# A change to a kernel

A Trainium2 kernel in raw Bass. Each change is traced through the code before it is run; then its result is given, and at the end why.

## The kernel

This version passes the check below. Parts that the changes do not touch are left out, as marked.

~~~python
from contextlib import ExitStack
import numpy as np
import concourse.bass as bass
from concourse import mybir
F32 = mybir.dt.float32
I32 = mybir.dt.int32
BF16 = mybir.dt.bfloat16
ALU = mybir.AluOpType
ACT = mybir.ActivationFunctionType
AX = mybir.AxisListType
P = 128
DEPTH = 4
TPG = 4
TPU = 2
class Chain:
    def __init__(self, eng, sem):
        self.eng, self.sem, self.n, self.i, self.per = eng, sem, 0, None, 0
    def value(self):
        return self.n if self.i is None else self.i * self.per + (self.n - self.start * self.per)
    def link(self, ins):
        ins.then_inc(self.sem, 1)
        self.n += 1
        self.eng.wait_ge(self.sem, self.value())
    def enter(self, i, per, start=0):
        self.i, self.per, self.at, self.start = i, per, self.n, start
# ... lines 26 to 28 left out
def build(nc, a, out):
    N, D = a["x"].shape
    E = a["src"].shape[0]
    NT = -(-N // P)
# ... lines 33 to 35 left out
    H, _, O = a["L0_gnn_Ws"].shape
    R = a["L1_gnn_rel_emb"].shape[0]
    NE, _, FH = a["L0_ffn_w1"].shape
    FF = a["L1_ffn_w1"].shape[1]
    KD = D // P
    UNIT = TPU * P
    UNITS = (E + NT * (UNIT - 1)) // UNIT
    GROUPS = -(-UNITS * TPU // TPG)
    GROUPS = -(-GROUPS // DEPTH) * DEPTH
    ST = GROUPS * TPG
    UNITS = ST // TPU
    MT = (2 * N + NE * (P - 1)) // P
# ... lines 48 to 52 left out
    CH = 5
    NCH = NT // CH
# ... lines 55 to 63 left out
    expert_out = dram("expert_out", (MT * P, D), F32)
    score_d = dram("score_d", (NT * P, 1), F32)
    def sb(name, shape, dt=F32, c=ctx):
        return c.enter_context(nc.sbuf_tensor(name, shape, dt))
    def ps(name, shape, c):
        return c.enter_context(nc.psum_tensor(name, shape, F32))
    phase_sems = []
    def sem(name):
        phase_sems.append(nc.alloc_semaphore(name=name))
        return phase_sems[-1]
# ... lines 74 to 77 left out
    X = sb("X", [P, NT, D])
# ... lines 79 to 91 left out
    before = sb("before", [P, P])
    padrow = sb("padrow", [P, NT])
    eps = sb("eps", [P, 1])
    sixes = sb("sixes", [P, NT, 6])
    norm_of = sb("norm_of", [P, 4, NT])
    turn = {e: ctx.enter_context(nc.semaphore(f"turn_{e}")) for e in ("pool", "dve", "act", "sp")}
    def hold(eng, name):
        eng.sem_inc(turn[name], 1)
    def ring(G, depth):
        assert G % depth == 0
        def pipeline(eng, ahead, behind, step):
            for s in range(-ahead, depth):
                step(s, None)
            with eng.Fori(1, G // depth - 1) as q:
                for r in range(depth):
                    step(None, (q, r))
            for s in range(G - depth, G + behind):
                step(s, None)
        def locate(s, dyn, shift):
            if dyn is None:
                g = s + shift
                return None if g < 0 or g >= G else (g, g // depth, g % depth)
            q, r = dyn
            return q * depth + (r + shift), q + (r + shift) // depth, (r + shift) % depth
        def back(eng, s, g, n, per=1, extra=0):
# ... lines 117 to 138 stand in the diff
            mean, gap, var, inv = (norm_of[:, j, at] for j in range(4))
            even_mean, even_var, odd_mean, odd_var = (sixes[:, at, j] for j in (1, 2, 4, 5))
            link(v.tensor_tensor(mean, even_mean, odd_mean, ALU.add))
            link(v.tensor_scalar(mean, mean, 0.5, None, ALU.mult))
            link(v.tensor_tensor(gap, even_mean, odd_mean, ALU.subtract))
            link(v.tensor_tensor(gap, gap, gap, ALU.mult))
            link(v.tensor_tensor(var, even_var, odd_var, ALU.add))
            v.scalar_tensor_tensor(var, gap, D / 4.0, var, ALU.mult, ALU.add).then_inc(self.spread, 1)
            dve.wait_ge(self.std, i + 1)
            hold(dve, "dve")
            link(v.reciprocal(inv, var))
        def scalar_std(self, act, i, t0, n):
            act.wait_ge(self.spread, i + 1)
            hold(act, "act")
            var = norm_of[:, 2, bass.ds(t0, n)]
            nc.scalar.activation(var, var, ACT.Sqrt, bias=eps[:, :], scale=1.0 / D).then_inc(self.std, 1)
        def normalised(self, dst, t):
            return nc.vector.tensor_scalar(dst, X[:, bass.ds(t, 1), :].rearrange("p a d -> p (a d)"),
                                           norm_of[:, 0, bass.ds(t, 1)], norm_of[:, 3, bass.ds(t, 1)],
                                           ALU.subtract, ALU.mult)
        def norm(self, dve, at):
# ... lines 160 to 172 stand in the diff
            ins.then_inc(self.turned, 1)
        def copy(self, act, at):
            t, q, r = at
            act.wait_ge(self.turned, t + 1)
            self.back(act, self.product, t, CH)
            nc.scalar.activation(self.xT[:, r, :, :],
                                 self.psT[:, r % 2, 0:D].rearrange("p (a b) -> p a b", a=KD),
                                 ACT.Copy).then_inc(self.copied, 1)
# ... lines 181 to 189 stand in the diff
            def step(s, dyn):
                nxt, now = (self.locate(s, dyn, d) for d in (1, 0))
                if nxt is not None:
                    self.transposes(pe, nxt)
                if now is not None:
                    self.products(pe, now, weight)
            self.pipeline(pe, 1, 0, step)
        def run_act(self, act):
            self.scalar_std(act, 0, 0, NT)
            self.pipeline(act, 0, 0, lambda s, dyn: self.copy(act, self.locate(s, dyn, 0)))
        def run_dve(self, dve, use):
            def step(s, dyn):
                soon, now = (self.locate(s, dyn, d) for d in (2, 0))
                if soon is not None:
                    self.norm(dve, soon)
                if now is not None:
                    dve.wait_ge(self.product, now[0] + 1)
                    use(now)
            self.pipeline(dve, 2, 0, step)
    class Sort:
        def __init__(self, tag, c, rows, cols, buckets, unit, units, oh=None, run=None, psum=None):
            self.rows, self.cols, self.B, self.unit, self.units = rows, cols, buckets, unit, units
            self.oh = oh if oh is not None else sb(tag + "_oh", [rows, buckets, cols], c=c)
            self.run = run if run is not None else sb(tag + "_run", [rows, buckets, cols], c=c)
            self.tot = sb(tag + "_tot", [rows, buckets], c=c)
            self.small = sb(tag + "_small", [P, 8, buckets], c=c)
            self.smalli = sb(tag + "_smalli", [P, 2, buckets], I32, c=c)
            self.ucount = sb(tag + "_ucount", [P, units], c=c)
            self.psum = psum if psum is not None else ps(tag + "_ps", [P, 512], c)
            self.totals, self.sums = sem(tag + "_totals"), sem(tag + "_sums")
# ... lines 220 to 224 left out
        def vector(self, dve, link, bucket, tile_of_unit, where, parts, placed):
# ... lines 226 to 228 left out
            flat = "p b c -> p (b c)"
# ... lines 230 to 301 left out
    with ExitStack() as c:
# ... lines 303 to 318 left out
        chain = sem("chain1")
        records0 = scatter_sems("rec0")
        dn = Dense("ln0", c, W0)
        after = big[0][:, :, :].rearrange("p t e -> p (t e)")
# ... lines 323 to 327 left out
        def carve(at, shape, dt=F32):
# ... lines 329 to 333 left out
        relpick, at = carve(0, (5 * REL_STEP, R))
        col_hot, at = carve(at, (5, ST), BF16)
        row_hot, at = carve(at, (5, P), BF16)
        row_part, at = carve(at, (5, 6, P), BF16)
# ... lines 338 to 350 left out
        wloaded, wready, fready, fstored = sem("wloaded"), sem("wready"), sem("fready"), [sem(f"fst{r}") for r in range(CH)]
        ppipeline, plocate, pback = ring(PE_COLS, 5)
        assert XREL0 - REL_STEP * PE_COLS <= 5 * REL_STEP
        with nc.Block() as block:
            @block.sync
            def _(sp):
                flat = "(p c) -> p c"
                sp.dma_start(raw[:, 0, :], a["src"].rearrange(flat, p=EP)).then_inc(loaded, 16)
                sp.dma_start(raw[:, 1, :], a["dst"].rearrange(flat, p=EP)).then_inc(loaded, 16)
                sp.dma_start(raw[:, 2, :], a["edge_type_200"].rearrange(flat, p=EP)).then_inc(loaded, 16)
                sp.dma_start(elem[:, :], a["edge_weight"].rearrange(flat, p=EP)).then_inc(loaded, 16)
# ... lines 362 to 364 left out
                sp.dma_start(X[0:LAST, NT - 1, :], a["x"][(NT - 1) * P:N, :]).then_inc(xloaded, 16)
                for j in range(KD):
                    sp.dma_start(wcat[:, j, 0:D].rearrange("p (h o) -> p h o", h=H),
                                 a["L0_gnn_Ws"][:, j * P:(j + 1) * P, :].rearrange("h p o -> p h o"))\
                        .then_inc(wloaded, 16)
                sp.dma_start(awb[:, :, :].rearrange("p h o -> p (h o)"),
                             a["L0_gnn_aw"].rearrange("h o -> (h o)").partition_broadcast(P)).then_inc(wloaded, 16)
                sp.dma_start(biasrow[:, 0:D],
                             a["L0_gnn_bs"].rearrange("h o -> (h o)").partition_broadcast(P)).then_inc(wloaded, 16)
# ... lines 374 to 391 left out
            def _(pool):
# ... lines 393 to 417 left out
            def _(dve):
# ... lines 419 to 421 left out
                v.memset(X[:, NT - 1, :], 0.0).then_inc(zeroed, 1)
                dve.wait_ge(consts, 12)
                dve.wait_ge(loaded, 64)
                def place(l):
# ... lines 426 to 436 left out
                    def slots(lo, hi):
# ... lines 438 to 440 left out
                        link(v.scalar_tensor_tensor(slot[l][:, lo:hi], ts[:, 1, lo:hi], float(ST), ts[:, 2, lo:hi],
                                                    ALU.mult, ALU.add))
# ... lines 443 to 449 left out
                dve.wait_ge(wloaded, 16 * (KD + 2))
                for part, off in ((1, 0), (0, H)):
                    aw = awb[:, :, part * O:(part + 1) * O]
                    for j in range(KD):
                        link(v.tensor_tensor(awprod[:, :, :], wcat[:, j, 0:D].rearrange("p (h o) -> p h o", h=H),
                                             aw, ALU.mult))
                        link(v.tensor_reduce(wcat[:, j, D + off:D + off + H], awprod[:, :, :], AX.X, ALU.add))
                    link(v.tensor_tensor(awprod[:, :, :], biasrow[:, 0:D].rearrange("p (h o) -> p h o", h=H),
                                         aw, ALU.mult))
# ... lines 459 to 465 stand in the diff
                    if not isinstance(t, int) or t >= CH:
                        dve.wait_ge(fstored[r], q * 16)
                    v.tensor_tensor(frow[:, r, :], dn.psF[:, r % 2, 0:W0], biasrow[:, :], ALU.add)\
                        .then_inc(fready, 1)
                    dve.wait_ge(fready, t + 1)
                    dve.sem_inc(dn.used, 1)
                dn.run_dve(dve, features)
                place(1)
                dve.wait_ge(rel_loaded, 64)
                link(v.tensor_tensor(w3r[:, :, :], w3r[:, :, :],
                                     arow.unsqueeze(1).to_broadcast([P, 3 * KD, 3 * D]), ALU.mult))
                link(v.tensor_reduce(wcol[:, :], w3r[:, :, :], AX.X, ALU.add))
                for j in range(KD):
                    link(v.tensor_scalar(relwb[:, j, :], ones[:, :], wcol[:, 2 * KD + j:2 * KD + j + 1], None,
                                         ALU.mult))
                dve.wait_ge(rel_t, 1)
                v.tensor_copy(relT[:, :, :], dn.psT[:, 0, 0:KD * R].rearrange("p (j r) -> p j r", j=KD))\
# ... lines 483 to 517 left out
            def _(act):
                dn.run_act(act)
                def scale(s, dyn):
                    t, q, r = plocate(s, dyn, 0)
                    act.wait_ge(marked, t * 2 + 2)
                    pback(act, put, t, 5)
                    hold(act, "act")
                    for f in range(6):
                        ins = nc.scalar.activation(row_part[:, r, f, :], row_hot[:, r, :], ACT.Copy,
                                                   scale=pieces[:, f, bass.ds(t, 1)])
                    ins.then_inc(scaled, 1)
                ppipeline(act, 0, 0, scale)
                act.wait_ge(put, PE_COLS)
                nc.scalar.activation(by_pe[:, :, :], psP[:, :, 0:ST], ACT.Copy).then_inc(put_copied, 1)
                act.wait_ge(put_copied, 1)
            @block.tensor
            def _(pe):
# ... lines 535 to 561 left out
    def edge_phase(l, c, table, width, accw, acc, rec, own_off, own_n, heads, post):
# ... lines 563 to 569 left out
        psT = ps(tag + "psT", [P, 2, 512], c)
# ... lines 571 to 574 left out
        S = {n: sem(tag + n) for n in names}
        fetched = [sem(tag + f"rows_landed{r}") for r in range(DEPTH)]
        ownland = [sem(tag + f"own_landed{r}") for r in range(DEPTH)]
        chain = sem(tag + "chain")
        pipeline, locate, back = ring(GROUPS, DEPTH)
        with nc.Block() as block:
            @block.sync
            def _(sp):
# ... lines 583 to 586 left out
                def step(s, dyn):
                    at = locate(s, dyn, 0)
                    if at is None:
                        return
                    g, q, r = at
                    back(sp, S["own_e"], g, DEPTH)
                    hold(sp, "sp")
                    for j in range(2):
                        t = sp.value_load(unit_tile[l][0:1, bass.ds(g * 2 + j, 1)], min_val=0, max_val=NT - 1)
                        sp.dma_start(ownv[:, r, j, :], table[bass.ds(t * P, P), own_off:own_off + own_n])\
                            .then_inc(ownland[r], 16)
                pipeline(sp, 0, 0, step)
            @block.gpsimd
            def _(pool):
                def step(s, dyn):
                    at = locate(s, dyn, 0)
                    if at is None:
                        return
                    g, q, r = at
                    back(pool, S["summed"], g, DEPTH)
                    pool.wait_ge(S["gidx_ready"], g + 1)
                    hold(pool, "pool")
                    for t in range(TPG):
                        pool.indirect_dma_start(
                            out=rows[:, r, t, 0:width], out_offset=None, in_=table,
                            in_offset=bass.IndirectOffsetOnAxis(ap=gidx[:, r, t:t + 1], axis=0))\
                            .then_inc(fetched[r], 16)
                pipeline(pool, 0, 0, step)
            @block.vector
            def _(dve):
# ... lines 617 to 637 left out
                def add(at, tiles, j):
# ... lines 639 to 641 left out
                    if not (isinstance(g, int) and g == 0 and j == 0):
                        dve.wait_ge(S["added"], g * 2 + j)
                    d = acc[:, bass.ds(tiles[j], 1), :].rearrange("p a w -> p (a w)")
                    v.tensor_tensor(d, d, psO[:, 2 * (r % 2) + j, 0:accw], ALU.add).then_inc(S["added"], 1)
                def step(s, dyn):
                    nxt, now, last = (locate(s, dyn, d) for d in (2, 0, -2))
# ... lines 648 to 664 left out
            def _(act):
# ... lines 666 to 673 left out
                def step(s, dyn):
                    soon, nxt, now = (locate(s, dyn, d) for d in (3, 1, 0))
                    if now is not None:
                        post["exp"](act, now, rows, sc, S)
                    if nxt is not None:
                        g, q, r = nxt
                        act.wait_ge(S["turned"], g + 1)
                        back(act, S["own_e"], g, 2)
                        nc.scalar.activation(ohT[:, r % 2, :, :].rearrange("p t n -> p (t n)"), psT[:, r % 2, :],
                                             ACT.Copy).then_inc(S["ohT_ready"], 1)
                    if soon is not None:
                        indices(soon)
                    if now is not None and post.get("scale"):
                        post["scale"](act, now, oh, S)
                pipeline(act, 3, 0, step)
            @block.tensor
            def _(pe):
                def step(s, dyn):
                    nxt, now, last = (locate(s, dyn, d) for d in (1, 0, -1))
# ... lines 693 to 718 left out
    with ExitStack() as c2:
        acc0 = sb("acc0", [P, NT, A0], c=c2)
        with ExitStack() as c:
# ... lines 722 to 757 left out
            def l0_clamp(dve, v, at, rows, psA, sc, S, fetched):
# ... lines 759 to 761 left out
                v.tensor_scalar(s, s, -1.0 / 20.0, 0.0, ALU.mult, ALU.min).then_inc(S["score"], 1)
# ... lines 763 to 775 left out
        with ExitStack() as c:
# ... lines 777 to 789 left out
            chain = sem("chain3")
# ... lines 791 to 794 left out
            with nc.Block() as block:
                @block.sync
                def _(sp):
                    sp.dma_start(gw[:, :, :], a["L0_ffn_gate_w"].rearrange("(j p) e -> p j e", p=P)).then_inc(gloaded, 16)
                    sp.dma_start(gb[:, :], a["L0_ffn_gate_b"].partition_broadcast(P)).then_inc(gloaded, 16)
                    sp.wait_ge(zset, 1)
                    rest = expert_in.rearrange("(p s) d -> p s d", p=P)
                    for s0 in range(0, MT, 8):
                        n = min(8, MT - s0)
                        sp.dma_start(rest[:, s0:s0 + n, :], zero[:, 0:n, :]).then_inc(zfilled, 16)
                @block.gpsimd
                def _(pool):
# ... lines 807 to 812 left out
                    for j in range(2):
                        for t in range(NT):
                            n = LAST if t == NT - 1 else P
                            at = j * NT + t
                            pool.indirect_dma_start(
                                out=expert_in,
                                out_offset=bass.IndirectOffsetOnAxis(ap=tokslot[0:n, at:at + 1], axis=0),
# ... lines 820 to 822 left out
                def _(dve):
                    v = nc.vector
                    ch = Chain(dve, chain)
# ... lines 826 to 828 left out
                    link(v.reciprocal(w, w))
                    for h in range(H):
                        f = acc0[:, :, h * O:(h + 1) * O]
# ... lines 832 to 838 stand in the diff
                        v.tensor_tensor(prob[:, bass.ds(t, 1), :].rearrange("p a e -> p (a e)"),
                                        dn.psF[:, r % 2, 0:NE], gb[:, :], ALU.add).then_inc(dn.used, 1)
                        dn.normalised(XN[:, bass.ds(t, 1), :].rearrange("p a d -> p (a d)"), t).then_inc(kept_rows, 1)
                    dn.run_dve(dve, logits)
                    dve.wait_ge(kept_rows, NT)
                    dve.wait_ge(dn.used, NT)
# ... lines 845 to 848 left out
                    link(v.tensor_reduce(col[:, 0, :], prob[:, :, :], AX.X, ALU.max))
                    v.tensor_tensor(prob[:, :, :], prob[:, :, :], over(col[:, 0, :]), ALU.subtract).then_inc(shifted, 1)
                    dve.wait_ge(exped, 1)
                    link(v.tensor_reduce(col[:, 1, :], prob[:, :, :], AX.X, ALU.add))
                    link(v.reciprocal(col[:, 2, :], col[:, 1, :]))
                    link(v.tensor_tensor(prob[:, :, :], prob[:, :, :], over(col[:, 2, :]), ALU.mult))
                    for j in range(2):
                        link(v.tensor_reduce(col[:, 3 + j, :], prob[:, :, :], AX.X, ALU.max))
                        link(v.tensor_tensor(pick[:, :, :], prob[:, :, :], over(col[:, 3 + j, :]), ALU.is_equal))
                        link(v.tensor_tensor(pick[:, :, :], pick[:, :, :],
                                             srt.small[:, 7, 0:NE].unsqueeze(1).to_broadcast(full), ALU.mult)
                             if j else v.tensor_scalar(srt.small[:, 7, 0:NE], iota[:, 0:NE], -1.0, float(NE),
                                                       ALU.mult, ALU.add))
                        if j == 0:
                            link(v.tensor_tensor(pick[:, :, :], pick[:, :, :],
                                                 srt.small[:, 7, 0:NE].unsqueeze(1).to_broadcast(full), ALU.mult))
                        link(v.tensor_reduce(keys[:, j, :], pick[:, :, :], AX.X, ALU.max))
# ... lines 866 to 881 left out
                def _(act):
                    dn.run_act(act)
                    act.wait_ge(shifted, 1)
                    nc.scalar.activation(prob[:, :, :], prob[:, :, :], ACT.Exp).then_inc(exped, 1)
                @block.tensor
                def _(pe):
                    pe.wait_ge(gloaded, 32)
                    dn.run_pe(pe, gw)
                    srt.tensor(pe)
            end_phase()
            with ExitStack() as cc:
# ... lines 893 to 911 left out
                pipeline, locate, back = ring(MT, DEPTH)
                with nc.Block() as block:
                    @block.sync
                    def _(sp):
                        def step(s, dyn):
                            t, q, r = locate(s, dyn, 0)
                            back(sp, S["turned"], t, DEPTH)
                            sp.dma_start(xs[:, r, :], expert_in[bass.ds(t * P, P), :]).then_inc(xland[r], 16)
                            back(sp, S["y"], t, DEPTH)
                            hold(sp, "sp")
                            e = sp.value_load(texp[0:1, bass.ds(t, 1)], min_val=0, max_val=NE - 1)
                            for w, d in ((w1s, a["L0_ffn_w1"]), (w2s, a["L0_ffn_w2"]), (w3s, a["L0_ffn_w3"])):
                                sp.dma_start(w[:, r, :, :], d[bass.ds(e, 1), :, :]
                                             .rearrange("e (j p) n -> p (e j) n", p=P)).then_inc(wland[r], 16)
                        pipeline(sp, 0, 0, step)
                    @block.gpsimd
                    def _(pool):
                        scatter_records(pool, 1, records1[0], 1, 3)
                        pool.wait_ge(rel_scored, XREL_STEPS)
                        scatter_records(pool, 1, records1[1], 3, TURNS)
                        for r in range(DEPTH):
                            pool.wait_ge(ystored[r], 16 * (MT // DEPTH))
                    @block.vector
                    def _(dve):
                        v = nc.vector
                        def step(s, dyn, relations=False):
# ... lines 938 to 971 left out
                    def _(act):
                        def step(s, dyn):
                            nxt, now, last = (locate(s, dyn, d) for d in (1, 0, -1))
                            if nxt is not None:
# ... lines 976 to 978 left out
                                nc.scalar.activation(xsT[:, r % 2, :, :], psX[:, r % 2, 0:D].rearrange("p (a b) -> p a b", a=KD),
                                                     ACT.Copy).then_inc(S["xsT_ready"], 1)
# ... lines 981 to 985 left out
                            if last is not None:
                                t, q, r = last
                                act.wait_ge(S["y_copied"], t + 1)
                                act.dma_start(expert_out[bass.ds(t * P, P), :], ys[:, r, :]).then_inc(ystored[r], 16)
                        pipeline(act, 1, 1, step)
                    @block.tensor
                    def _(pe):
                        def step(s, dyn):
                            nxt, now, last = (locate(s, dyn, d) for d in (1, 0, -1))
                            if nxt is not None:
                                t, q, r = nxt
                                pe.wait_ge(xland[r], q * 16 + 16)
                                back(pe, S["xsT_ready"], t, 2)
# ... lines 999 to 1002 left out
                            if now is not None:
# ... lines 1004 to 1006 left out
                                for w, p_, name, freed in ((w1s, psH1, "h1", "gated"), (w2s, psH2, "h2", "hidden")):
                                    back(pe, S[freed], t, 2)
# ... lines 1009 to 1013 left out
                            if last is not None:
                                t, q, r = last
                                pe.wait_ge(S["hidden"], t + 1)
                                back(pe, S["y_copied"], t, 2)
# ... lines 1018 to 1020 left out
                                ins.then_inc(S["y"], 1)
                        pipeline(pe, 1, 1, step)
                end_phase()
# ... lines 1024 to 1029 stand in the diff
                dn = Dense("ln2", cc, W1)
# ... lines 1031 to 1037 stand in the diff
                fready, fstored = sem("f4_ready"), [sem(f"f4st{r}") for r in range(CH)]
                moment_steps = sem("moment_steps")
                with nc.Block() as block:
                    @block.sync
# ... lines 1042 to 1047 stand in the diff
                            sp.dma_start(table1[bass.ds(t * P, P), :], frow[:, r, :]).then_inc(fstored[r], 16)
                        dn.pipeline(sp, 0, 0, store)
                        for r in range(CH):
                            sp.wait_ge(fstored[r], 16 * NCH)
                    @block.gpsimd
                    def _(pool):
                        for i in range(NCH + 1):
                            for j in range(2 if i < NCH else 0):
# ... lines 1056 to 1062 stand in the diff
                                pool.wait_ge(token_land[(i - 1) % 2], 32 * CH * ((i + 1) // 2))
                                pool.sem_inc(token_have, 1)
                    @block.vector
                    def _(dve):
                        v = nc.vector
                        ch = Chain(dve, chain)
                        link = ch.link
                        dve.wait_ge(wloaded, 16)
                        for j in range(KD):
                            for e in range(2):
                                link(v.tensor_copy(wn[:, j, D + e:D + e + 1], wcol[:, e * KD + j:e * KD + j + 1]))
# ... lines 1074 to 1076 left out
                        link(v.tensor_copy(relW[0:R - P, 1, :], psR[0:R - P, D:2 * D]))
                        def mix(i):
                            dve.wait_ge(token_have, i + 1)
                            for j in range(2):
# ... lines 1081 to 1094 stand in the diff
                                steps[0] += 1
                                ins.then_inc(moment_steps, 1)
                                dve.wait_ge(moment_steps, i * dn.LINKS + steps[0])
                            dn.moments(dve, link, i, i * CH, CH)
                            assert steps[0] == dn.LINKS
                        def step(s, dyn):
                            soon = dn.locate(s, dyn, 2)
                            if soon is not None:
                                if soon[2] == 0:
                                    moments(soon[1])
                                dn.norm(dve, soon)
                        dn.pipeline(dve, 2, -2, step)
                    @block.scalar
                    def _(act):
                        def step(s, dyn):
                            now, last = (dn.locate(s, dyn, d) for d in (0, -1))
                            if now is not None:
# ... lines 1112 to 1114 left out
                                dn.copy(act, now)
                            if last is not None:
                                t, q, r = last
                                act.wait_ge(dn.product, t + 1)
                                if not isinstance(t, int) or t >= CH:
                                    act.wait_ge(fstored[r], q * 16)
                                nc.scalar.activation(frow[:, r, :], dn.psF[:, r % 2, 0:W1], ACT.Copy)\
# ... lines 1122 to 1127 stand in the diff
                        pe.wait_ge(wloaded, 16)
                        for b, n in ((0, P), (1, R - P)):
                            for j in range(KD):
                                ins = pe.matmul(psR[0:n, b * D:(b + 1) * D], relT[:, j, b * P:b * P + n],
# ... lines 1132 to 1138 stand in the diff
            def l1_onehots(v, at, rows, S):
                g, q, r = at
                v.tensor_tensor(rows[:, r, :, W1:A1], rec[:, bass.ds(g * TPG, TPG), 2:3].to_broadcast([P, TPG, R]),
# ... lines 1142 to 1154 left out
            def l1_leak(dve, v, at, rows, psA, sc, S, fetched):
# ... lines 1156 to 1158 left out
                v.scalar_tensor_tensor(s, s, 0.01, s, ALU.mult, ALU.max).then_inc(S["score"], 1)
# ... lines 1160 to 1163 left out
            def l1_scale(act, at, oh, S):
# ... lines 1165 to 1168 left out
                for t in range(TPG):
                    ins = nc.scalar.activation(oh[:, r, t, :], oh[:, r, t, :], ACT.Copy,
# ... lines 1171 to 1178 left out
            def l1_share(dve, v, at, rows, sc, S):
                g, q, r = at
                dve.wait_ge(tail, g * 2 + 1)
                v.tensor_tensor(inverse[:, r % 2, :], sc[:, r % 2, :, 0], inverse[:, r % 2, :], ALU.mult)\
                    .then_inc(tail, 1)
            edge_phase(1, c, table1, W1, A1, acc1, rec, D, 2, 1,
# ... lines 1185 to 1208 stand in the diff
                    link = Chain(dve, chain).link
# ... lines 1210 to 1279 stand in the diff
        Z = sb("Z", [P, NT, D], c=c)
        zT = sb("zT", [P, KD, NT * P], c=c)
        wrc = sb("wrc", [P, KD, 1], c=c)
# ... lines 1283 to 1295 left out
        psHid = ps("f_psH", [P, 2, 512], c)
        psY = ps("f_psY", [P, 2, 512], c)
        xland, wloaded, chain, rowland, kept_rows = (sem(n) for n in ("w6_xl", "w6_loaded", "chain6", "rowland", "kept_rows6"))
# ... lines 1299 to 1304 left out
        YF = sb("YF", [P, NT, D], c=c)
        with nc.Block() as block:
            @block.sync
            def _(sp):
                with nc.allow_non_contiguous_dma(reason="one small vector, row j * 128 + p to partition p"):
                    sp.dma_start(wrc[:, :, :], a["L1_ffn_wr"].rearrange("(j p) o -> p j o", p=P)).then_inc(wloaded, 16)
                sp.dma_start(brc[:, :], a["L1_ffn_br"].partition_broadcast(P)).then_inc(wloaded, 16)
# ... lines 1312 to 1316 left out
                sp.wait_ge(dn.used, NT)
# ... lines 1318 to 1321 left out
                with sp.Fori(0, NCH - 1) as i:
                    sp.wait_ge(final, i + 1)
                    sp.dma_start(out[bass.ds(i * (CH * P), CH * P), :].rearrange("(t p) d -> p t d", p=P),
                                 X[:, bass.ds(i * CH, CH), :]).then_inc(outd, 16)
                sp.wait_ge(final, NCH)
                t0 = (NCH - 1) * CH
                sp.dma_start(out[t0 * P:(NT - 1) * P, :].rearrange("(t p) d -> p t d", p=P), X[:, t0:NT - 1, :])\
                    .then_inc(outd, 16)
                sp.dma_start(out[(NT - 1) * P:N, :], X[0:LAST, NT - 1, :]).then_inc(outd, 16)
                sp.wait_ge(outd, 16 * (NCH + 1))
            @block.vector
            def _(dve):
# ... lines 1334 to 1336 left out
                dve.wait_ge(wloaded, 32)
                dn.moments(dve, link, 0, 0, NT)
                def scores(at):
                    t, q, r = at
                    v.tensor_tensor(score[:, bass.ds(t, 1)], dn.psF[:, r % 2, 0:1], brc[:, :], ALU.add)\
                        .then_inc(dn.used, 1)
# ... lines 1343 to 1364 left out
                with dve.Fori(0, NCH) as i:
                    dve.wait_ge(biased, i + 1)
                    for k in range(CH):
                        t = bass.ds(i * CH + k, 1)
                        xt, y = (m[:, t, :].rearrange("p a d -> p (a d)") for m in (X, YF))
# ... lines 1370 to 1372 left out
            def _(act):
                dn.scalar_std(act, 0, 0, NT)
                def keep(t):
                    at = t, t // CH, t % CH
                    dn.copy(act, at)
                    act.wait_ge(dn.copied, t + 1)
                    nc.scalar.activation(zT[:, :, t * P:(t + 1) * P], dn.xT[:, at[2], :, :], ACT.Copy)\
                        .then_inc(zTc, 1)
                def chunk(i, beside=lambda n: None):
# ... lines 1382 to 1389 left out
                    for k in range(CH):
# ... lines 1391 to 1393 left out
                        nc.scalar.activation(YF[:, bass.ds(i * CH + k, 1), :].rearrange("p a d -> p (a d)"),
                                             psY[:, k % 2, 0:D], ACT.Copy).then_inc(yd, 1)
# ... lines 1396 to 1402 left out
            def _(pe):
                pe.wait_ge(wloaded, 32)
# ... lines 1405 to 1444 left out
            def _(pool):
                pool.sem_inc(chunk_free, 1)
                pool.wait_ge(kept_rows, NT)
                nc.gpsimd.tensor_tensor(X[:, :, :], X[:, :, :], Z[:, :, :], ALU.add).then_inc(residual, 1)
                pool.wait_ge(xland, 64)
                with pool.Fori(0, NCH) as i:
                    pool.wait_ge(yd, i * CH + CH)
                    hold(pool, "pool")
                    y = YF[:, bass.ds(i * CH, CH), :]
                    nc.gpsimd.tensor_tensor(y, y, b2[:, :].unsqueeze(1).to_broadcast([P, CH, D]), ALU.add)\
                        .then_inc(biased, 1)
# ... lines 1456 to 1475 left out
~~~

## The check

Each version is built for the chip and then run in the instruction-level simulator with its race detector on. The run must end, and the outputs must be finite and agree with the reference within bounds. A version can fail by a data race, a semaphore race, a deadlock, NaN or inf, wrong values, a read of memory that it has not written, or a refusal by the build. The simulator fills memory that was never written with NaN and refuses most reads of bytes that still belong to an earlier tile.

## Change 1, to the kernel above

~~~diff
--- before.py
+++ after.py
@@ -117,22 +117,27 @@
             if not isinstance(g, int) or g - n >= 0:
                 eng.wait_ge(s, (g - n + 1) * per + extra)
         return pipeline, locate, back
+    by_tiles = ring(NT, CH)
+    def bank(eng, s, at):
+        t, q, r = at
+        by_tiles[2](eng, s, t, next(n for n in range(1, CH + 1) if (r - n) % CH % 2 == r % 2))
+    def halves(t0, n):
+        for t in range(n):
+            at = bass.ds(t0 + t, 1)
+            ins = nc.vector.bn_stats(sixes[:, at, :].rearrange("p a s -> p (a s)"),
+                                     X[:, at, :].rearrange("p a d -> p (a d)"))
+        return ins
     class Dense:
-        def __init__(self, tag, c, width, banks=2):
-            self.width, self.banks = width, banks
-            self.pipeline, self.locate, self.back = ring(NT, CH)
+        def __init__(self, tag, c, width):
+            self.width = width
+            self.pipeline, self.locate, self.back = by_tiles
             self.xn = sb(tag + "_xn", [P, CH, D], c=c)
             self.xT = sb(tag + "_xT", [P, CH, KD, P], c=c)
             self.psT = ps(tag + "_psT", [P, 2, 512], c)
-            self.psF = ps(tag + "_psF", [P, banks, 512], c)
+            self.psF = ps(tag + "_psF", [P, 2, 512], c)
             self.spread, self.std, self.normed, self.turned, self.copied, self.product, self.used = (
                 sem(tag + "_" + n) for n in ("spread", "std", "normed", "turned", "copied", "product", "used"))
         LINKS = 7
-        def halves(self, dve, t0, n):
-            for t in range(n):
-                ins = nc.vector.bn_stats(sixes[:, bass.ds(t0 + t, 1), :].rearrange("p a s -> p (a s)"),
-                                         X[:, bass.ds(t0 + t, 1), :].rearrange("p a d -> p (a d)"))
-            return ins
         def moments(self, dve, link, i, t0, n):
             v = nc.vector
             at = bass.ds(t0, n)
@@ -160,13 +165,10 @@
             t, q, r = at
             self.back(dve, self.turned, t, CH)
             self.normalised(self.xn[:, r, :], t).then_inc(self.normed, 1)
-        def bank(self, eng, s, at, banks=2):
-            t, q, r = at
-            self.back(eng, s, t, next(n for n in range(1, CH + 1) if (r - n) % CH % banks == r % banks))
         def transposes(self, pe, at):
             t, q, r = at
             pe.wait_ge(self.normed, t + 1)
-            self.bank(pe, self.copied, at)
+            bank(pe, self.copied, at)
             for j in range(KD):
                 ins = pe.transpose(self.psT[:, r % 2, j * P:(j + 1) * P], self.xn[:, r, j * P:(j + 1) * P],
                                    ident[:, :])
@@ -181,9 +183,9 @@
         def products(self, pe, at, weight):
             t, q, r = at
             pe.wait_ge(self.copied, t + 1)
-            self.bank(pe, self.used, at, self.banks)
+            bank(pe, self.used, at)
             for j in range(KD):
-                ins = pe.matmul(self.psF[:, r % self.banks, 0:self.width], self.xT[:, r, j, :],
+                ins = pe.matmul(self.psF[:, r % 2, 0:self.width], self.xT[:, r, j, :],
                                 weight[:, j, 0:self.width], start=(j == 0), stop=(j == KD - 1))
             ins.then_inc(self.product, 1)
         def run_pe(self, pe, weight):
@@ -459,7 +461,7 @@
                     link(v.tensor_reduce(biasrow[:, D + off:D + off + H], awprod[:, :, :], AX.X, ALU.add))
                 dve.sem_inc(wready, 1)
                 dve.wait_ge(xloaded, 32)
-                link(dn.halves(dve, 0, NT))
+                link(halves(0, NT))
                 dn.moments(dve, link, 0, 0, NT)
                 def features(at):
                     t, q, r = at
@@ -832,7 +834,7 @@
                         link(v.tensor_tensor(f, f, acc0[:, :, D + h:D + h + 1].to_broadcast([P, NT, O]), ALU.mult))
                     link(v.tensor_tensor(X[:, :, :], X[:, :, :], acc0[:, :, 0:D], ALU.add))
                     dve.wait_ge(gloaded, 32)
-                    link(dn.halves(dve, 0, NT))
+                    link(halves(0, NT))
                     dn.moments(dve, link, 0, 0, NT)
                     def logits(at):
                         t, q, r = at
@@ -1024,6 +1026,7 @@
     with ExitStack() as c4:
         acc1 = sb("acc1", [P, NT, A1], c=c4)
         relW = sb("relW", [P, 2, D], c=c4)
+        loops = sb("loops", [P, NT, 2 * D], c=c4)
         with ExitStack() as c:
             rec = sb("rec1", [P, ST, 4], I32, c=c)
             with ExitStack() as cc:
@@ -1031,7 +1034,12 @@
                 wn = sb("wn", [P, KD, W1], c=cc)
                 frow = sb("frow1", [P, CH, W1], c=cc)
                 psR = ps("psR", [P, 512], cc)
-                token_rows = sb("token_rows", [P, 2, NT, D], c=cc)
+                flat = acc1[:, :, :].rearrange("p t w -> p (t w)")
+                token_rows = (flat[:, 0:NT * D].rearrange("p (t d) -> p t d", t=NT),
+                              sb("token_rows1", [P, NT, D], c=cc))
+                wl = flat[:, NT * D:NT * D + 2 * KD * D].rearrange("p (j n) -> p j n", j=KD)
+                psL = ps("psL", [P, 2, 512], cc)
+                looped, loop_kept, wl_loaded = sem("looped"), sem("loop_kept"), sem("wl_loaded")
                 token_land, token_have, mixed = [sem("tok_l0"), sem("tok_l1")], sem("tok_have"), sem("tok_mixed")
                 wloaded, wready, chain = sem("w4_loaded"), sem("w4_ready"), sem("chain4")
                 rel_p = sem("rel_product")
@@ -1042,6 +1050,9 @@
                     def _(sp):
                         sp.dma_start(wn[:, :, 0:D], a["L1_gnn_weight_neighbor"].rearrange("(j p) n -> p j n", p=P))\
                             .then_inc(wloaded, 16)
+                        for e, w in enumerate(("L1_gnn_loop_weight", "L1_gnn_evolve_loop_weight")):
+                            sp.dma_start(wl[:, :, e * D:(e + 1) * D], a[w].rearrange("(j p) n -> p j n", p=P))\
+                                .then_inc(wl_loaded, 16)
                         def store(s, dyn):
                             t, q, r = dn.locate(s, dyn, 0)
                             sp.wait_ge(fready, t + 1)
@@ -1056,7 +1067,7 @@
                                 for t in range(i * CH, (i + 1) * CH):
                                     at = j * NT + t
                                     pool.indirect_dma_start(
-                                        out=token_rows[:, j, t, :], out_offset=None, in_=expert_out,
+                                        out=token_rows[j][:, t, :], out_offset=None, in_=expert_out,
                                         in_offset=bass.IndirectOffsetOnAxis(ap=tokslot[:, at:at + 1], axis=0))\
                                         .then_inc(token_land[i % 2], 16)
                             if i:
@@ -1081,14 +1092,14 @@
                                 for k in range(CH):
                                     t = bass.ds(i * CH + k, 1)
                                     xt, row = (m.rearrange("p a d -> p (a d)")
-                                               for m in (X[:, t, :], token_rows[:, j, t, :]))
+                                               for m in (X[:, t, :], token_rows[j][:, t, :]))
                                     ins = v.scalar_tensor_tensor(xt, row, wts[:, j, t], xt, ALU.mult, ALU.add)
                                 ins.then_inc(mixed, 1)
                                 dve.wait_ge(mixed, i * 2 + (1 + j))
                         def moments(i):
                             mix(i)
                             hold(dve, "dve")
-                            dn.halves(dve, i * CH, CH).then_inc(moment_steps, 1)
+                            halves(i * CH, CH).then_inc(moment_steps, 1)
                             steps = [1]
                             dve.wait_ge(moment_steps, i * (dn.LINKS) + 1)
                             def link(ins):
@@ -1122,6 +1133,10 @@
                                     .then_inc(fready, 1)
                                 act.wait_ge(fready, t + 1)
                                 act.sem_inc(dn.used, 1)
+                                act.wait_ge(looped, t + 1)
+                                hold(act, "act")
+                                nc.scalar.activation(loops[:, bass.ds(t, 1), :].rearrange("p a n -> p (a n)"),
+                                                     psL[:, r % 2, :], ACT.Copy).then_inc(loop_kept, 1)
                         dn.pipeline(act, 0, 1, step)
                     @block.tensor
                     def _(pe):
@@ -1132,7 +1147,21 @@
                                                 wn[:, j, 0:D], start=(j == 0), stop=(j == KD - 1))
                         ins.then_inc(rel_p, 1)
                         pe.wait_ge(wready, 1)
-                        dn.run_pe(pe, wn)
+                        pe.wait_ge(wl_loaded, 32)
+                        def step(s, dyn):
+                            nxt, now = (dn.locate(s, dyn, d) for d in (1, 0))
+                            if nxt is not None:
+                                dn.transposes(pe, nxt)
+                            if now is not None:
+                                t, q, r = now
+                                pe.wait_ge(dn.copied, t + 1)
+                                bank(pe, loop_kept, now)
+                                for j in range(KD):
+                                    ins = pe.matmul(psL[:, r % 2, :], dn.xT[:, r, j, :], wl[:, j, :],
+                                                    start=(j == 0), stop=(j == KD - 1))
+                                ins.then_inc(looped, 1)
+                                dn.products(pe, now, wn)
+                        dn.pipeline(pe, 1, 0, step)
                 end_phase()
             inverse = sb("inverse", [P, 2, TPG], c=c)
             steps, tail = sem("l1_steps"), sem("l1_tail")
@@ -1185,24 +1214,17 @@
                        dict(onehots=l1_onehots, score=(l1_edge, l1_pair, l1_leak), exp=l1_exp,
                             scale=l1_scale, payload=(l1_inverse, l1_share)))
         with ExitStack() as c:
-            dn = Dense("ln3", c, 2 * D, banks=3)
-            wl = sb("wl", [P, KD, 2 * D], c=c)
             cnt = sb("cnt", [P, CH, R], c=c)
             cntT = sb("cntT", [P, CH, 2, P], c=c)
             deg = sb("deg", [P, 2, NT], c=c)
-            upd = sb("upd", [P, 2, D], c=c)
+            upd = sb("upd", [P, CH, D], c=c)
+            psC = ps("psC", [P, 2, 512], c)
             psG = ps("psG", [P, 2, 512], c)
-            psC = dn.psT[:, :, D:D + 2 * P]
-            wloaded, chain = sem("w5_loaded"), sem("chain5")
+            chain, updated = sem("chain5"), sem("updated")
             cready, cturned, ccopied, gsum = sem("c_ready"), sem("c_turned"), sem("c_copied"), sem("g_sum")
-            added, clamped, looped, evolved = sem("u_added"), sem("u_clamped"), sem("u_looped"), sem("u_evolved")
+            added, clamped, looped = sem("u_added"), sem("u_clamped"), sem("u_looped")
+            pipeline, locate, back = by_tiles
             with nc.Block() as block:
-                @block.sync
-                def _(sp):
-                    sp.dma_start(wl[:, :, 0:D], a["L1_gnn_loop_weight"].rearrange("(j p) n -> p j n", p=P))\
-                        .then_inc(wloaded, 16)
-                    sp.dma_start(wl[:, :, D:2 * D], a["L1_gnn_evolve_loop_weight"].rearrange("(j p) n -> p j n", p=P))\
-                        .then_inc(wloaded, 16)
                 @block.vector
                 def _(dve):
                     v = nc.vector
@@ -1210,70 +1232,65 @@
                     link(v.tensor_reduce(deg[:, 0, :], acc1[:, :, W1:A1], AX.X, ALU.add))
                     link(v.tensor_scalar(deg[:, 0, :], deg[:, 0, :], 0.0, None, ALU.is_gt))
                     link(v.tensor_scalar(deg[:, 1, :], deg[:, 0, :], -1.0, 1.0, ALU.mult, ALU.add))
-                    def update(at):
-                        t, q, r = at
-                        b, f = r % 2, r % dn.banks
-                        xt = X[:, bass.ds(t, 1), :].rearrange("p a d -> p (a d)")
-                        agg = acc1[:, bass.ds(t, 1), 0:D].rearrange("p a w -> p (a w)")
+                    def update(s, dyn):
+                        t, q, r = locate(s, dyn, 0)
+                        b = r % 2
+                        at = bass.ds(t, 1)
+                        xt, agg, loop, evolve = (m.rearrange("p a w -> p (a w)") for m in (
+                            X[:, at, :], acc1[:, at, 0:D], loops[:, at, 0:D], loops[:, at, D:2 * D]))
+                        v.scalar_tensor_tensor(xt, loop, deg[:, 0, at], xt, ALU.mult, ALU.add).then_inc(looped, 1)
                         dve.wait_ge(gsum, t + 1)
-                        v.tensor_tensor(upd[:, b, :], psG[:, b, 0:D], agg, ALU.add).then_inc(added, 1)
+                        v.tensor_tensor(upd[:, r, :], psG[:, b, 0:D], agg, ALU.add).then_inc(added, 1)
+                        dve.wait_ge(looped, t * 2 + 1)
+                        v.scalar_tensor_tensor(xt, evolve, deg[:, 1, at], xt, ALU.mult, ALU.add).then_inc(looped, 1)
                         if not isinstance(t, int) or t >= 1:
-                            dve.wait_ge(dn.used, t)
+                            dve.wait_ge(updated, t)
                             hold(dve, "dve")
-                            dn.halves(dve, t - 1, 1)
+                            halves(t - 1, 1)
                         dve.wait_ge(added, t + 1)
-                        v.scalar_tensor_tensor(xt, upd[:, b, :], 0.0, xt, ALU.max, ALU.add).then_inc(clamped, 1)
-                        dve.wait_ge(clamped, t + 1)
-                        v.scalar_tensor_tensor(xt, dn.psF[:, f, 0:D], deg[:, 0, bass.ds(t, 1)], xt, ALU.mult,
-                                               ALU.add).then_inc(looped, 1)
-                        dve.wait_ge(looped, t + 1)
-                        v.scalar_tensor_tensor(xt, dn.psF[:, f, D:2 * D], deg[:, 1, bass.ds(t, 1)], xt, ALU.mult,
-                                               ALU.add).then_inc(dn.used, 1)
-                    dn.run_dve(dve, update)
-                    dve.wait_ge(dn.used, NT)
-                    link(dn.halves(dve, NT - 1, 1))
+                        dve.wait_ge(looped, t * 2 + 2)
+                        v.scalar_tensor_tensor(xt, upd[:, r, :], 0.0, xt, ALU.max, ALU.add).then_inc(updated, 1)
+                    pipeline(dve, 0, 0, update)
+                    dve.wait_ge(updated, NT)
+                    link(halves(NT - 1, 1))
                 @block.scalar
                 def _(act):
                     def step(s, dyn):
-                        soon, nxt = (dn.locate(s, dyn, d) for d in (2, 1))
+                        soon, nxt = (locate(s, dyn, d) for d in (2, 1))
                         if nxt is not None:
                             t, q, r = nxt
                             act.wait_ge(cturned, t + 1)
-                            dn.copy(act, nxt)
-                            dn.back(act, gsum, t, CH)
+                            back(act, gsum, t, CH)
                             nc.scalar.activation(cntT[:, r, 0, :], psC[:, r % 2, 0:P], ACT.Copy)
                             nc.scalar.activation(cntT[0:R - P, r, 1, :], psC[0:R - P, r % 2, P:2 * P], ACT.Copy)\
                                 .then_inc(ccopied, 1)
                         if soon is not None:
                             t, q, r = soon
-                            dn.back(act, cturned, t, CH)
+                            back(act, cturned, t, CH)
                             hold(act, "act")
                             nc.scalar.activation(cnt[:, r, :],
                                                  acc1[:, bass.ds(t, 1), W1:A1].rearrange("p a w -> p (a w)"),
                                                  ACT.Copy).then_inc(cready, 1)
-                    dn.pipeline(act, 2, 0, step)
+                    pipeline(act, 2, 0, step)
                 @block.tensor
                 def _(pe):
-                    pe.wait_ge(wloaded, 32)
                     def step(s, dyn):
-                        nxt, now = (dn.locate(s, dyn, d) for d in (1, 0))
+                        nxt, now = (locate(s, dyn, d) for d in (1, 0))
                         if nxt is not None:
                             t, q, r = nxt
-                            dn.bank(pe, ccopied, nxt)
-                            dn.transposes(pe, nxt)
                             pe.wait_ge(cready, t + 1)
+                            bank(pe, ccopied, nxt)
                             pe.transpose(psC[:, r % 2, 0:P], cnt[:, r, 0:P], ident[:, :])
                             pe.transpose(psC[0:R - P, r % 2, P:2 * P], cnt[:, r, P:R], ident[:, :])\
                                 .then_inc(cturned, 1)
                         if now is not None:
                             t, q, r = now
                             pe.wait_ge(ccopied, t + 1)
-                            dn.bank(pe, added, now)
+                            bank(pe, added, now)
                             pe.matmul(psG[:, r % 2, 0:D], cntT[:, r, 0, :], relW[:, 0, :], start=True, stop=False)
                             pe.matmul(psG[:, r % 2, 0:D], cntT[0:R - P, r, 1, :], relW[0:R - P, 1, :], start=False,
                                       stop=True).then_inc(gsum, 1)
-                            dn.products(pe, now, wl)
-                    dn.pipeline(pe, 1, 0, step)
+                    pipeline(pe, 1, 0, step)
             end_phase()
     with ExitStack() as c:
         dn = Dense("ln4", c, 1)
~~~

### Trace

1. The hunks, in order.
- Dense and ring: `by_tiles = ring(NT, CH)`, free functions `bank` and `halves`. `banks=3` disappears and psF always has 2 banks.
- transposes/products: call `bank(...)`, slot `r % 2`.
- Phases 1 and 3: `link(halves(0, NT))`.
- c4: new `loops` [P, NT, 2D].
- Phase 4 memory: `token_rows[0]` and `wl` are views of `acc1`; `token_rows1`, `psL` (2 banks), semaphores `looped`, `loop_kept`, `wl_loaded`.
- Phase 4 sync/pool/dve: two weight loads; token rows addressed as `token_rows[j]`.
- Phase 4 act: wait `looped`, hold, copy psL to loops, inc `loop_kept`.
- Phase 4 pe: wait `wl_loaded` 32, own step with loop matmuls before `dn.products`.
- Last L1 GNN phase: Dense ln3, its weights and its sync block go; `upd` [P, CH, D], own `psC`, semaphore `updated`; vector, act and pe rewritten.

2. Does `bank` still return the right distance? Slots 0..4 use banks 0,1,0,1,0. For r=0, n=1 gives (−1)%5=4, bank 0, so n=1. For r=1, n=1 gives slot 0, n=2 gives slot 4, n=3 gives slot 3, so n=3. For r=2, 3, 4 n=2. `by_tiles[2]` is `back(eng, s, g, n)`, so tile 5 waits for count 5 and tile 6 for count 4. These are the last users of the same banks. Every printed caller of `dn.halves` and `self.bank` is converted. Calls in omitted lines cannot be seen.

3. What is D? `psL[:, r % 2, :]` is 512 wide and goes to a 2D-wide row, so the copy needs D = 256. `psO[..., 0:accw]` in one 512-column bank with A1 at least D+R and R above 128 keeps D below 384, and D is KD*P. D is bound to an input shape whose value is not printed; 256 fits every printed bound. Then `wl[:, j, :]` is 512 columns, one bank of fp32, within the matmul output limit stated by the Trainium skill's PSUM page.

4. Do the acc1 views overlap? Row 0 takes columns 0 to NT*256, `wl` the next KD*2D = 1024. acc1 holds NT*A1, where A1 is W1+R with R above 128 and W1 at least 256, so more than 128 columns per tile remain. Ten tiles leave at least 1280, enough for 1024. At NT = 5 it could be short if R were small, but `edge_type_200` points to R = 200, and then even 5 tiles leave about 1010 to 1020. The printed loops with dynamic middles and CH=5 imply NT of at least 10. The views are disjoint.

5. Who writes acc1 in phase 4 besides these? No printed phase 4 instruction does. The accumulate `v.tensor_tensor(d, d, psO..., ALU.add)` in `edge_phase` needs zeroes first; the line that sets them is omitted. `edge_phase` takes `acc` as an argument for both layers, and its vector prologue is omitted too. Three vector lines before the `relW[0:R - P...]` copy are omitted as well. The printed lines show no conflict.

6. Token rows: Pool gathers `token_rows[j][:, t, :]`, waits `token_land`, increments `token_have`; DVE waits `token_have` i+1 before `mix(i)`. Each tile and j has its own bytes, so there is no reuse. The weights: two DMAs add 16 each to `wl_loaded`, and PE waits for 32, the full total.

7. Phase 4 handshakes by hand. PE s=−1: transposes(0). s=0: transposes(1), wait `copied` 1, loop matmuls into psL bank 0, `looped`=1, products bank 0, `product`=1. ACT s=0 copies xT 0; s=1 copies xT 1, then last=0: `product` 1, frow, `fready` 1, `used` 1, `looped` 1, loops[0], `loop_kept` 1. PE s=2, now=2 needs `loop_kept` 1: met.
Tile 5 (r=0) is the tight one. PE s=5 first does transposes(6), r=1, n=3: `copied` 4. Then it needs `copied` 6 and `loop_kept` 5. ACT step 5 copies xT 5 (transposed in PE step 4), then keeps tile 4, whose `looped` and `product` came in PE step 4. At PE s=4, transposes(5) needs `copied` 5, which ACT step 4 gives before its tail. No cycle. Then `bank(used)` for 5 needs `used` 5, raised before `loop_kept` 5.

8. xT reuse: `copy` waits `product` t−4. The loop matmuls precede products on PE, and the Trainium skill's TensorE page states that matmuls start and complete in program order, so `product` covers their reads. psL: ACT reads after `looped` t+1; PE rewrites after `loop_kept`. PSUM: psT 2 + psF 2 + psR 1 + psL 2 = 7 banks of 8.

9. The last increment: tile NT−1 gives `loop_kept` = NT, and no wait asks for NT; PE stops at or below NT−1. Is the final write to loops[NT−1] ordered before its reader and before the phase clears its semaphores? The data reader is DVE, two phases later. Between them ACT runs all of `edge_phase`, and the PSUM page gives the ScalarE queue as strict FIFO; DVE there waits for work that depends on later ACT copies, such as ohT. The data order follows. The increment against the clear depends on the end of the Block and `end_phase`, whose lines are omitted. Phase 1 ends with `act.wait_ge(put_copied, 1)`, which could be an explicit drain or serve another purpose. This stays an open risk, not a finding.

10. Does loops hold what ln3 made? The old ln3 ran no `moments`; it normalised the same X with the `norm_of` left by phase 4. X is last changed by `mix(i)` before `moments(i)`, so ln2's xT is the same matrix. The weight halves keep their order: loop first, evolve second.

11. The last L1 GNN phase, DVE. Tile 0: X += loop*deg0, `looped` 1; wait `gsum` 1; upd[0], `added` 1; wait `looped` 1; X += evolve*deg1, `looped` 2; waits `added` 1, `looped` 2; X += max(upd, 0), `updated` 1. Tile 1: `looped` 3, `added` 2, wait 3, `looped` 4, wait `updated` 1, bn_stats of tile 0. Tile 7: first count 15, second 16, matching t*2+1 and t*2+2. Every read-after-write on X has a semaphore wait, as the VectorE page requires. upd slot 0 is rewritten at tile 5; by then tile 4 waited `updated` 4. After the loop `updated` NT is waited before the last bn_stats, which is linked. `clamped` is merely unused.

12. The last L1 GNN phase, PE and ACT. ACT s=−2 cnt 0; PE s=−1 waits `cready` 1, psC 0, `cturned` 1; ACT s=−1 copies cntT 0, `ccopied` 1, then cnt 1; PE s=0: `cready` 2, psC 1, then `ccopied` 1, `gsum` 1. Tile 5: transposes need `ccopied` 5, from ACT step 3, whose `cturned` 5 came in PE step 3. psG for 5 needs `added` 5, from DVE tile 4 after `gsum` 5 of PE step 4. cntT reuse waits `gsum` t−4, cnt reuse `cturned` t−4. No cycle. psC and psG are separate banks, 4 in all.

13. SBUF: `loops` adds 2048*NT bytes across the edge phase, and phase 4 gives back 1024*NT by the acc1 view. NT and the omitted tensors prevent a total.

14. Weighing: every printed count closes. The riskiest new access is ACT's read of `psL` and its reuse, closed by `bank(pe, loop_kept, now)`. Open are the unwaited last `loop_kept`, which could be a semaphore race at the clear, and the space for `loops`. The forecast is a pass.

Verdict before the run: it passes the check (chance of passing: 71 in 100).

### Result

The version passed the check.

## Why change 1 passed

A near version failed with a data race:

~~~text
RaceCondition: Single-core race (core 0)
WRITE(upd) without proper synchronization with prior op READ(upd) which is DVE instruction #3175, but this WRITE is only synchronized with DVE instructions through #3173.
Prior Instruction I-11175 : DVE TensorScalarPtr wait:S[u_looped]>=10 out=[dt.float32@X_set+1024:[[6400, 128], [1, 256]]] in=[dt.float32@upd_set:[[512, 128], [1, 256]], 0, dt.float32@X_set+1024:[[6400, 128], [1, 256]]] op0=AluOpType.max reverse0=False op1=AluOpType.add reverse1=False apply_transpose=False is_tensor_scalar_addr=False is_scalar_tensor_tensor=True is_tensor_tensor_scan=False negate_second_output=False  update:S[updated]++1
[cut]
~~~

From that version to this one:

~~~diff
--- before.py
+++ after.py
@@ -1218,5 +1218,5 @@
             cntT = sb("cntT", [P, CH, 2, P], c=c)
             deg = sb("deg", [P, 2, NT], c=c)
-            upd = sb("upd", [P, 2, D], c=c)
+            upd = sb("upd", [P, CH, D], c=c)
             psC = ps("psC", [P, 2, 512], c)
             psG = ps("psG", [P, 2, 512], c)
@@ -1241,5 +1241,5 @@
                         v.scalar_tensor_tensor(xt, loop, deg[:, 0, at], xt, ALU.mult, ALU.add).then_inc(looped, 1)
                         dve.wait_ge(gsum, t + 1)
-                        v.tensor_tensor(upd[:, b, :], psG[:, b, 0:D], agg, ALU.add).then_inc(added, 1)
+                        v.tensor_tensor(upd[:, r, :], psG[:, b, 0:D], agg, ALU.add).then_inc(added, 1)
                         dve.wait_ge(looped, t * 2 + 1)
                         v.scalar_tensor_tensor(xt, evolve, deg[:, 1, at], xt, ALU.mult, ALU.add).then_inc(looped, 1)
@@ -1250,5 +1250,5 @@
                         dve.wait_ge(added, t + 1)
                         dve.wait_ge(looped, t * 2 + 2)
-                        v.scalar_tensor_tensor(xt, upd[:, b, :], 0.0, xt, ALU.max, ALU.add).then_inc(updated, 1)
+                        v.scalar_tensor_tensor(xt, upd[:, r, :], 0.0, xt, ALU.max, ALU.add).then_inc(updated, 1)
                     pipeline(dve, 0, 0, update)
                     dve.wait_ge(updated, NT)
~~~

The tightest reuse is in the DVE `update` of the last L1 GNN phase. At tile t the write of `upd` is covered only by earlier waits. The latest of these on `updated`, which the reads of `upd` raise, is `dve.wait_ge(updated, t)` from the previous tile, which gives a count of t-1 and so covers the reads of tiles 0 to t-2. The read of tile t-1 is not covered.

With `CH` = 5 the ring index runs 0, 1, 2, 3, 4, 0, so the near version's `b = r % 2` gives slot 0 to both tile 4 and tile 5. Tile 5 would overwrite `upd` before anything had waited for tile 4's read.

The message fits this. The prior instruction waits `u_looped` >= 10, which is t*2+2 for t = 4, and touches `X_set+1024`, which is 4*256. The writer is likely tile 5's `tensor_tensor`, since the message does not print it.

`upd = sb("upd", [P, CH, D], c=c)` with `upd[:, r, :]` sends tile 5 back to the slot of tile 0. The `updated` >= 4 wait in tile 4 already covers that slot. `psG` keeps two banks because `bank(pe, added, now)` uses distance 1 at r = 0.

The deciding rule comes from the message: a write must be synchronized with the earlier DVE read, even on the same engine. What the near version does on a chip was not run.

The trace in hindsight. The forecast was right. Step 11 decided it: slot 0 of `upd` is rewritten at tile 5, after tile 4 waited `updated` 4, which covers tile 0. It did not mention that r % 2 repeats across tiles 4 and 5, though step 2 had that sequence for the banks. One argument in step 4 is false: it offers 1010 to 1020 spare columns at 5 tiles as enough, but `wl` needs 1024, so it would not fit there. The conclusion of step 4 holds, because 25 tiles leave more than 128 * 25 = 3200 columns. Step 3 inferred D = 256, and the message's row of 6400 with 256 columns confirms it and gives NT = 25. R = 200 in step 4 is a guess from a name. Steps 5 and 9 left the zeroing of `acc1` and the clear after the last `loop_kept` to omitted lines. The pass settles both for the check, and also the space left open in step 13.

To carry over. When a buffer is indexed by `r % 2` inside a ring of odd depth, check the wrap, where two consecutive tiles share a slot. Find a wait already made that covers the earlier tile's read before the new write, even on one engine.
